# A change to a kernel

A Trainium2 kernel in raw Bass. Each change is traced through the code before it is run; then its result is given, and at the end why.

## The kernel

This version passes the check below. Parts that the changes do not touch are left out, as marked.

~~~python
from contextlib import ExitStack
import concourse.bass as bass
from concourse import mybir
F32 = mybir.dt.float32
F32R = mybir.dt.float32r
F32R_LOST = (1 << 12) - 1
I32 = mybir.dt.int32
AXIS_X = mybir.AxisListType.X
ALU = mybir.AluOpType
ACT = mybir.ActivationFunctionType
P = 128
EPS = 1e-5
LN2 = 0.6931471805599453
DEN_SHIFT = 31
EXP_SET = "natural_log_exp_and_others"
SILU_SET = "silu_and_others"
TM_K, TM_V, TM_R, DECAY, FIRST, LN_G, LN_B, XW, XU = range(9)
N_VEC = 9
def decoder_layer(nc, x, ctx_t, wk_t, wv_t, wr_t, wo_t, vecs_in, gate_t, up_t, down_t, ffn_scales, down_s, out):
    B, T, D = x.shape
    I = gate_t.shape[1]
    C = D // P
    TB = T // P
    NI = I // P
    HALF = T // 2
    HB = HALF // P
    NU = 2 * NI
    NB = 4
    A_STEPS = ["stat1", "turn1", "mix_k", "mix_v", "kv0", "mix_r", "kv1", "front0"]
    for c in range(C):
        A_STEPS += [f"back{c}"] + [f"kv{c + 2}"] * (c + 2 < C) + [f"r{2 * c - 4}", f"r{2 * c - 3}"] * (c + 2 >= C)
        A_STEPS += [f"part{c}"] + [f"front{c + 1}"] * (c + 1 < C) + [f"fin{c}"]
    A_STEPS += ["turn2", "stat2", "return2", "rw", "wo"]
    A_STEPS += [f"x1_{t}" for t in range(TB)] + ["stat3", "turn3", "xfront0"]
    for c in range(C):
        A_STEPS += [f"xback{c}"] + [f"xpart{c}"] + [f"xfront{c + 1}"] * (c + 1 < C) + [f"xfin{c}"]
    A_STEPS += ["y"] + [f"xf_{t}" for t in range(TB)] + ["stat4", "turn4", "z4"]
    uses = []
    for s in A_STEPS:
        if s in ("turn1", "turn2", "return2", "wo", "turn3", "y", "turn4"):
            uses += [(s, c) for c in range(C)]
        elif s[:2] == "kv":
            uses += [("k", int(s[2:])), ("v", int(s[2:]))]
        elif s in [f"r{c}" for c in range(C)]:
            uses.append(("r", int(s[1:])))
    USES = len(uses)
    assert C == TB == NB and USES % NB == 0
    def use(s, c):
        return uses.index((s, c))
    ctx = ExitStack()
    with ctx:
        def sb(name, *shape, dt=F32):
            return ctx.enter_context(nc.sbuf_tensor("t_" + name, [P, *shape], dt))
        wk, wv, wr, wo = (sb(n, C, D) for n in ("wk", "wv", "wr", "wo"))
        gate, up = sb("gate", C, I, dt=F32R), sb("up", C, I, dt=F32R)
        down = sb("down", NI, D, dt=F32R)
# ... lines 57 to 59 left out
        ident = sb("ident", P)
# ... lines 61 to 68 left out
        xf = sb("xf", TB, D)
# ... lines 70 to 74 left out
        z4h, z4l = sb("z4h", C, T, dt=F32R), sb("z4l", C, T, dt=F32R)
# ... lines 76 to 90 left out
        low_bits = otile[:, :, :].bitcast(I32)
        ctxt = mixv
        wkv = zt
        bank = [ctx.enter_context(nc.psum_tensor(f"bank{j}", [P, T], F32)) for j in range(NB)]
        gu = [ctx.enter_context(nc.psum_tensor(f"gu{j}", [P, 2, HALF], F32)) for j in range(2)]
        dacc = [ctx.enter_context(nc.psum_tensor(f"dacc{j}", [P, D], F32)) for j in range(HB)]
        per, head = {}, {}
        def sem(name, count, before=0):
            s = ctx.enter_context(nc.semaphore(name))
            per[s.name], head[s.name] = count, before
            return s
        x_in, ctx_in = sem("x_in", 16), sem("ctx_in", 16)
        filled = sem("filled", USES)
        stat_done, aggr_done = sem("stat_done", 4 * TB), sem("aggr_done", 4 * TB)
        veps_done, rstd_done = sem("veps_done", 4), sem("rstd_done", 4)
        nmr_done = sem("nmr_done", 1)
        z_done = sem("z_done", 3 * TB)
        zn_done = sem("zn_done", TB)
        zt_done = sem("zt_done", C)
        diff_done = sem("diff_done", C)
        mix_done = sem("mix_done", 3 * C)
# ... lines 112 to 115 left out
        ks_done, xexp_done = sem("ks_done", C), sem("xexp_done", 2 * C)
# ... lines 117 to 120 left out
        num_done, den_done = sem("num_done", 2 * C), sem("den_done", 2 * C)
        log_done, rec_done = sem("log_done", 2 * C), sem("rec_done", 2 * C)
        refine_done = sem("refine_done", 4 * C)
        wkv_done = sem("wkv_done", 2 * C)
        lnt_done, rw_done = sem("lnt_done", C), sem("rw_done", C)
        x1_done, xf_done = sem("x1_done", TB), sem("xf_done", TB)
        z4h_done, z4l_done = sem("z4h_done", C), sem("z4l_done", C)
        hh_done, hl_done = sem("hh_done", NU), sem("hl_done", NU)
        gu_filled = [sem(f"gu_filled{j}", NU // 2) for j in range(2)]
        silu_done, h_done, downed = sem("silu_done", NU), sem("h_done", NU), sem("downed", NU)
        oscaled = sem("oscaled", TB)
        o_done = sem("o_done", TB)
        stored = [sem(f"stored{j}", 16 * TB // 2, 16) for j in range(2)]
        vec_in = sem("vec_in", 0)
        raw_in = {n: sem(f"{n}_raw", 0) for n in ("gate", "up", "down")}
        bits_done, inexact_done, summed, general_done = (
            sem("bits_done", 0), sem("inexact_done", 0), sem("summed", 0), sem("general_done", 0))
        w_in = {n: sem(f"{n}_in", 0) for n in ("wr", "wk", "wv", "wo", "gate", "up", "down")}
        ident_done, const_done, pre_act, pre_dve = (
            sem("ident_done", 0), sem("const_done", 0), sem("pre_act", 0), sem("pre_dve", 0))
        def need(eng, s, b, k):
            v = b * per[s.name] + k + head[s.name]
            if isinstance(v, int) and v <= 0:
                return
            eng.wait_ge(s, v)
        def need_filled(eng, b, s, c):
            need(eng, filled, b, use(s, c) + 1)
        READ = {"turn1": zt_done, "r": tanh_done, "k": gap_done, "v": newv_done, "turn2": zn_done,
                "return2": lnt_done, "wo": x1_done, "turn3": ks_done, "y": xf_done, "turn4": z4l_done}
        def need_drained(eng, b, s, c):
            n = use(s, c)
            before, k = uses[n - NB]
            need(eng, READ[before], b if n >= NB else b - 1, k + 1)
        AHEAD = {"stat1": 2, "back0": 1, "back1": 1, "back2": 1, "back3": 1, "turn2": 1, "stat2": 2, "return2": 2, "stat3": 3,
                 "xback0": 1, "xfin0": 1, "xfin1": 2, "xfin2": 2, "xfin3": 2}
        def ffn_unit(u):
            steps = [f"up{v}" for v in range(2)] + ["silu0"] if u == 0 else []
            steps += [f"prod{u}"] + ([f"rest{u - 1}"] if u else []) + [f"high{u}"]
            steps += [f"silu{u + 1}"] if u + 1 < NU else []
            steps += [f"up{u + 2}"] if u + 2 < NU else []
            steps += [f"down{u - 1}"] if u else []
            if u == NI:
                steps += ["out0"]
            if u == NU - 1:
                steps += [f"rest{u}", f"down{u}", "out1"]
            return steps
        F_STEPS = [s for u in range(NU) for s in ffn_unit(u)]
        def overlapped():
            steps, u = [], 0
            for s in A_STEPS:
                for _ in range(AHEAD.get(s, 0)):
                    steps += ffn_unit(u)
                    u += 1
                steps.append(s)
            assert u == NU
            return steps
        ORDER_AF = overlapped()
        def run_first(step):
            for s in A_STEPS:
                step(s, 0, None)
                if s == "turn3":
                    step("weigh", 0, None)
                if s == "y":
                    step("flag", 0, None)
        def run_rest(eng, step):
            with eng.Fori(1, B) as b:
                for s in ORDER_AF:
                    step(s, b, b - 1)
            for s in F_STEPS:
                step(s, None, B - 1)
        def run(eng, step):
            run_first(step)
            run_rest(eng, step)
        block = ctx.enter_context(nc.Block())
        @block.sync
        def _(sp):
            sp.dma_start(vecs[:, :, :], vecs_in.rearrange("p (n c) -> p n c", c=C)).then_inc(vec_in, 16)
            def load_x(b):
                need(sp, xf_done, b, 0)
                src = x[b, :, :] if isinstance(b, int) else x[bass.ds(b, 1), :, :].rearrange("a t d -> (a t) d")
                sp.dma_start(xres[:, :, :], src.rearrange("(n p) d -> p n d", p=P)).then_inc(x_in, 16)
            def load_ctx(b):
                need_filled(sp, b, "v", C - 1)
                src = ctx_t[b, :, :] if isinstance(b, int) else ctx_t[bass.ds(b, 1), :, :].rearrange("a d t -> (a d) t")
                sp.dma_start(ctxt[:, :, :], src.rearrange("(c p) t -> p c t", p=P)).then_inc(ctx_in, 16)
            load_x(0)
            for name, tile, src in (("wk", wk, wk_t), ("wv", wv, wv_t), ("wr", wr, wr_t), ("wo", wo, wo_t)):
                sp.dma_start(tile[:, :, :], src.rearrange("(c p) e -> p c e", p=P)).then_inc(w_in[name], 16)
            sp.dma_start(fsc[:, :, :], ffn_scales.rearrange("p (n i) -> p n i", i=NI)).then_inc(stored[0], 16)
            sp.dma_start(dsb[:, :], down_s.to_broadcast([P, D])).then_inc(stored[1], 16)
            ffn_w = (("gate", gate, gate_t), ("up", up, up_t), ("down", down, down_t))
            raw = {n: nc.dram_tensor(f"{n}_words", src.shape, F32, kind="Internal").ap() for n, _, src in ffn_w}
            for name, _, src in ffn_w:
                sp.dma_start(raw[name], src).then_inc(raw_in[name], 16)
            for name, tile, _ in ffn_w:
                sp.wait_ge(raw_in[name], 16)
                sp.dma_start(tile[:, :, :].bitcast(F32), raw[name].rearrange("(c p) i -> p c i", p=P)).then_inc(w_in[name], 16)
            def step(s, b, f):
                if s == "stat1" and not (isinstance(b, int) and b == 0):
                    load_x(b)
                if s == "back3":
                    load_ctx(b)
                if s.startswith("out"):
                    for j in range(HB):
                        n = int(s[3:]) * HB + j
                        need(sp, o_done, f, n + 1)
                        dst = out[f, :, :] if isinstance(f, int) else out[bass.ds(f, 1), :, :].rearrange("a t d -> (a t) d")
                        sp.dma_start(dst[n * P:(n + 1) * P, :], otile[:, n % 2, :]).then_inc(stored[n % 2], 16)
            run(sp, step)
            for j in range(2):
                need(sp, stored[j], B, 0)
        @block.gpsimd
        def _(pool):
            pool.memset(ident[:, :], 0.0).then_inc(ident_done, 1)
            pool.wait_ge(ident_done, 1)
            pool.affine_select(out=ident[:, :], in_=ident[:, :], compare_op=ALU.not_equal, fill=1.0,
                               base=0, pattern=[[-1, P]], channel_multiplier=1).then_inc(ident_done, 1)
            pool.memset(mhalf[:, :], -0.5).then_inc(ident_done, 1)
            pool.wait_ge(ident_done, 3)
            def step(s, b, f):
                if s.startswith("stat"):
                    k = int(s[4:])
                    need(pool, veps_done, b, k)
                    pool.tensor_tensor(rstd[:, :], veps[:, :], mhalf[:, :], ALU.pow).then_inc(rstd_done, 1)
            run(pool, step)
        @block.tensor
        def _(pe):
            pe.wait_ge(ident_done, 2)
            def turn(b, s, src, shift, made, before):
                for k in range(NB):
                    need(pe, made, b, before + k + 1)
                    for m in range(NB):
                        if k == 0:
                            need_drained(pe, b, s, m)
                        at = shift + m * P
                        done = pe.transpose(bank[m][:, k * P:(k + 1) * P], src[:, k, at:at + P], ident[:, :])
                        if k == NB - 1:
                            done.then_inc(filled, 1)
            def project(b, s, w, c, src):
                need_drained(pe, b, s, c)
                for k in range(C):
                    last = pe.matmul(bank[use(s, c) % NB][:, :], w[:, k, c * P:(c + 1) * P], src[:, k, :],
                                     start=(k == 0), stop=(k == C - 1))
                last.then_inc(filled, 1)
            def down_unit(u, f, exact):
                hf, i = divmod(u, NI)
                need(pe, hh_done, f, u + 1)
                need(pe, hl_done, f, u + 1)
                if i == 0 and hf:
                    need(pe, oscaled, f, hf * HB)
                for j in range(HB):
                    for part in (hh, hl):
                        last = pe.matmul(dacc[j][:, :], as_read(part[:, u % 3, j * P:(j + 1) * P], exact),
                                         as_read(down[:, i, :], exact), start=(i == 0 and part is hh),
                                         stop=(i == NI - 1 and part is hl))
                last.then_inc(downed, 1)
            def as_read(ap, exact):
                return ap if exact else ap.bitcast(F32)
            def step(s, b, f):
                first = isinstance(b, int) and b == 0
                if s in ("turn1", "turn3", "turn4"):
                    turn(b, s, z, 0, z_done, {"turn1": 0, "turn3": TB, "turn4": 2 * TB}[s])
                elif s.startswith("r") and s[1:].isdigit():
                    c = int(s[1:])
                    if c == 0:
                        if first:
                            pe.wait_ge(w_in["wr"], 16)
                        need(pe, mix_done, b, 3 * C)
                    project(b, "r", wr, c, z)
                elif s.startswith("kv"):
                    c = int(s[2:])
                    if first and c == 0:
                        pe.wait_ge(w_in["wk"], 16)
                    if c == 0:
                        need(pe, mix_done, b, C)
                    project(b, "k", wk, c, mixk)
                    if first and c == 0:
                        pe.wait_ge(w_in["wv"], 16)
                    if c == 0:
                        need(pe, mix_done, b, 2 * C)
                    project(b, "v", wv, c, mixv)
                elif s == "turn2":
                    turn(b, s, wkv, 1, wkv_done, 0)
                elif s == "return2":
                    turn(b, s, z, 0, zn_done, 0)
                elif s == "wo":
                    if first:
                        pe.wait_ge(w_in["wo"], 16)
                    need(pe, rw_done, b, C)
                    for m in range(TB):
                        need_drained(pe, b, s, m)
                        for k in range(C):
                            last = pe.matmul(bank[m][:, :], mixk[:, k, m * P:(m + 1) * P], wo[:, k, :],
                                             start=(k == 0), stop=(k == C - 1))
                        last.then_inc(filled, 1)
                elif s == "y":
                    turn(b, s, wkv, 1, wkv_done, C)
                elif s == "flag":
                    pe.wait_ge(inexact_done, 1)
                    pe.matmul(gu[0][0:1, 0, 0:1], inexact[:, :], ones[:, :], start=True, stop=True).then_inc(summed, 1)
            def ffn_step(s, f, exact):
                if s.startswith("up"):
                    u = int(s[2:])
                    hf, i = divmod(u, NI)
                    if u == 0:
                        need(pe, z4h_done, f, C)
                        need(pe, z4l_done, f, C)
                    if u >= 2:
                        need(pe, h_done, f, u - 1)
                    for side, w in enumerate((gate, up)):
                        for k in range(C):
                            for part in (z4h, z4l):
                                last = pe.matmul(gu[u % 2][:, side, :], as_read(w[:, k, i * P:(i + 1) * P], exact),
                                                 as_read(part[:, k, hf * HALF:(hf + 1) * HALF], exact),
                                                 start=(k == 0 and part is z4h), stop=(k == C - 1 and part is z4l))
                    last.then_inc(gu_filled[u % 2], 1)
                elif s.startswith("down"):
# ... lines 338 to 346 left out
        def _(act):
            loaded = []
            def table(name):
                if loaded[-1:] != [name]:
                    act.preload_act_table_set(name)
                    loaded.append(name)
            table(EXP_SET)
            act.wait_ge(vec_in, 16)
            act.wait_ge(pre_dve, 1)
            act.activation(ew[:, :], ew[:, :], ACT.Exp).then_inc(pre_act, 1)
            act.activation(keep[:, :], keep[:, :], ACT.Exp).then_inc(pre_act, 1)
            act.activation(s_old[:, :], s_old[:, :], ACT.Exp, scale=-1.0).then_inc(pre_act, 1)
            act.wait_ge(stored[0], 16)
            def split_h(u, f):
                need(act, h_done, f, u + 1)
                if u >= 3:
                    need(act, downed, f, u - 2)
                act.activation(hh[:, u % 3, :], h[:, u % 3, :], ACT.Copy).then_inc(hh_done, 1)
            def step(s, b, f):
                if s == "stat1":
                    table(EXP_SET)
                elif s == "turn1":
                    for c in range(C):
                        need_filled(act, b, s, c)
                        act.activation(zt[:, c, 1:], bank[c][:, :], ACT.Copy).then_inc(zt_done, 1)
                elif s.startswith("r") and s[1:].isdigit():
                    c = int(s[1:])
                    table(SILU_SET)
                    need_filled(act, b, "r", c)
                    act.activation(tanh_r[:, c, :], bank[use("r", c) % NB][:, :], ACT.Tanh, scale=0.5).then_inc(tanh_done, 1)
                elif s.startswith("front"):
                    c = int(s[5:])
# ... lines 379 to 396 left out
                elif s == "rw":
                    for c in range(C):
                        need_filled(act, b, "return2", c)
                        act.activation(mixk[:, c, :], bank[c][:, :], ACT.Identity, scale=half_g[:, c:c + 1],
                                       bias=half_b[:, c:c + 1]).then_inc(lnt_done, 1)
                elif s.startswith("xfront"):
                    c = int(s[6:])
# ... lines 404 to 407 left out
                elif s.startswith("xpart"):
                    c = int(s[5:])
                    table(EXP_SET)
                    need(act, den_done, b, C + c + 1)
                    act.activation(slot[:, c % 2, 1, :], slot[:, c % 2, 3, :], ACT.Ln).then_inc(log_done, 1)
                    need(act, log_done, b, C + c + 1)
                    act.activation(slot[:, c % 2, 1, :], slot[:, c % 2, 1, :], ACT.Exp, scale=-1.0).then_inc(rec_done, 1)
                elif s == "z4":
                    table(EXP_SET)
                    for c in range(C):
                        need_filled(act, b, "turn4", c)
                        act.activation(z4h[:, c, :], bank[c][:, :], ACT.Copy).then_inc(z4h_done, 1)
                elif s.startswith("silu"):
                    u = int(s[4:])
                    table(SILU_SET)
                    need(act, gu_filled[u % 2], f, u // 2 + 1)
                    act.activation(silu[:, u % 2, :], gu[u % 2][:, 0, :], ACT.Silu,
                                   scale=fsc[:, 0, u % NI:u % NI + 1]).then_inc(silu_done, 1)
                elif s.startswith("high"):
                    split_h(int(s[4:]), f)
            run(act, step)
        @block.vector
        def _(dve):
            dve.memset(zt[:, :, 0:1], 0.0)
            dve.memset(pmax[:, 0:1], -1e38)
            dve.memset(num_st[:, 0:1], 0.0)
            dve.memset(den_st[:, 0:1], 0.0)
# ... lines 435 to 441 left out
            dve.tensor_scalar(neg_wp[:, :], vecs[:, XW, :], 0.0, -1.0, ALU.max, ALU.mult).then_inc(const_done, 1)
            dve.tensor_scalar(keep[:, :], vecs[:, XW, :], 0.0, None, ALU.min).then_inc(const_done, 1)
            dve.wait_ge(const_done, 4)
            dve.tensor_tensor(bonus[:, :], vecs[:, XU, :], neg_wp[:, :], ALU.subtract).then_inc(const_done, 1)
            dve.wait_ge(const_done, 5)
            dve.tensor_scalar(ew[:, :], vecs[:, DECAY, :], 88.0, None, ALU.min)
            dve.tensor_scalar(c_new[:, :], bonus[:, :], 0.0, None, ALU.min)
            dve.tensor_scalar(half_g[:, :], vecs[:, LN_G, :], 0.5, None, ALU.mult)
            dve.tensor_scalar(half_b[:, :], vecs[:, LN_B, :], 0.5, None, ALU.mult)
            dve.tensor_scalar(s_old[:, :], bonus[:, :], 0.0, None, ALU.max).then_inc(pre_dve, 1)
            dve.wait_ge(pre_act, 3)
            dve.tensor_scalar(nw[:, :], ew[:, :], -1.0, None, ALU.mult).then_inc(const_done, 1)
            dve.wait_ge(const_done, 6)
            dve.wait_ge(stored[0], 16)
            dve.wait_ge(stored[1], 16)
            def token_stats(t, tile):
                dve.bn_stats(stats[:, t, :], tile).then_inc(stat_done, 1)
            def finish_stats(b, k):
                need(dve, stat_done, b, (k + 1) * TB)
                dve.memset(scrap[:, 0:1], 0.0)
                for t in range(TB):
                    dve.bn_aggr(mv[:, t, :], stats[:, t, :]).then_inc(aggr_done, 1)
                need(dve, aggr_done, b, (k + 1) * TB)
                dve.tensor_scalar(veps[:, :], mv[:, :, 1], EPS, None, ALU.add).then_inc(veps_done, 1)
                need(dve, rstd_done, b, k + 1)
            def normalise(b, k, src):
                for t in range(TB):
                    dve.tensor_scalar(z[:, t, :], src[:, t, :], mv[:, t, 0:1], rstd[:, t:t + 1],
                                      ALU.subtract, ALU.mult).then_inc(z_done, 1)
            def refine(b, c, r, num, den):
                sl = slot[:, c % 2]
                need(dve, rec_done, b, r + 1)
                dve.tensor_tensor(sl[:, den, :], sl[:, den, :], sl[:, 1, :], ALU.mult).then_inc(refine_done, 1)
                dve.tensor_tensor(sl[:, num, :], sl[:, num, :], sl[:, 1, :], ALU.mult).then_inc(refine_done, 1)
                need(dve, refine_done, b, 2 * r + 2)
                dve.scalar_tensor_tensor(out=wkv[:, c, 1:], in0=sl[:, den, :], scalar=2.0, in1=sl[:, num, :],
                                         op0=ALU.subtract, op1=ALU.mult, reverse0=True).then_inc(wkv_done, 1)
            def mix(b, tm, dst):
                for c in range(C):
                    need(dve, diff_done, b, c + 1)
                    dve.scalar_tensor_tensor(out=dst[:, c, :], in0=slot[:, 0, c, :], scalar=vecs[:, tm, c:c + 1],
                                             in1=zt[:, c, 0:T], op0=ALU.mult, op1=ALU.add).then_inc(mix_done, 1)
            def rest_h(u, f):
                need(dve, hh_done, f, u + 1)
                dve.tensor_tensor(hl[:, u % 3, :], h[:, u % 3, :], hh[:, u % 3, :].bitcast(F32),
                                  ALU.subtract).then_inc(hl_done, 1)
            def step(s, b, f):
                if s == "stat1":
                    need(dve, x_in, b, 16)
                    for t in range(TB):
                        token_stats(t, xres[:, t, :])
                    finish_stats(b, 0)
                    need_filled(dve, b - 1, "turn4", C - 1)
                    normalise(b, 0, xres)
                elif s == "mix_k":
                    for c in range(C):
                        need(dve, zt_done, b, c + 1)
                        dve.tensor_tensor(slot[:, 0, c, :], zt[:, c, 1:], zt[:, c, 0:T], ALU.subtract).then_inc(diff_done, 1)
                    mix(b, TM_K, mixk)
# ... lines 501 to 504 left out
                elif s.startswith("front"):
# ... lines 506 to 515 left out
                    dve.tensor_scalar(sl[:, 0, :], gap[:, :], nw[:, c:c + 1], 0.0, ALU.add, ALU.max).then_inc(arg_done, 1)
                    dve.tensor_scalar(sl[:, 1, :], gap[:, :], ew[:, c:c + 1], None, ALU.min).then_inc(arg_done, 1)
                    dve.tensor_scalar(sl[:, 2, :], gap[:, :], first, 0.0, ALU.subtract, ALU.min).then_inc(arg_done, 1)
                    dve.tensor_scalar(sl[:, 3, :], gap[:, :], first, 0.0, ALU.subtract, ALU.max).then_inc(arg_done, 1)
# ... lines 520 to 545 left out
                    need(dve, num_done, b, c + 1)
                    refine(b, c, c, 2, 0)
                elif s == "stat2":
                    for t in range(TB):
                        need_filled(dve, b, "turn2", t)
                        token_stats(t, bank[t][:, :])
                    finish_stats(b, 1)
                    dve.scalar_tensor_tensor(out=nmr[:, :], in0=mv[:, :, 0], scalar=-1.0, in1=rstd[:, :],
                                             op0=ALU.mult, op1=ALU.mult).then_inc(nmr_done, 1)
                elif s == "rw":
                    for c in range(C):
                        need(dve, lnt_done, b, c + 1)
                        dve.scalar_tensor_tensor(out=mixk[:, c, :], in0=tanh_r[:, c, :], scalar=1.0, in1=mixk[:, c, :],
                                                 op0=ALU.add, op1=ALU.mult).then_inc(rw_done, 1)
                elif s.startswith("x1_"):
                    t = int(s[3:])
                    need_filled(dve, b, "wo", t)
                    dve.tensor_tensor(xres[:, t, :], bank[t][:, :], xres[:, t, :], ALU.add).then_inc(x1_done, 1)
                    need(dve, x1_done, b, t + 1)
                    token_stats(t, xres[:, t, :])
                elif s == "stat3":
                    finish_stats(b, 2)
                    normalise(b, 2, xres)
                elif s.startswith("xfront"):
                    c = int(s[6:])
                    need_filled(dve, b, "turn3", c)
                    dve.memset(slot[:, c % 2, 1, 0:1], 1.0).then_inc(one_done, 1)
                    dve.scalar_tensor_tensor(out=slot[:, c % 2, 0, :], in0=ramp[:, :], scalar=neg_wp[:, c:c + 1],
                                             in1=bank[c][:, :], op0=ALU.mult, op1=ALU.add).then_inc(ks_done, 1)
                elif s.startswith("xback"):
                    c = int(s[5:])
# ... lines 577 to 597 left out
                elif s.startswith("xfin"):
                    c = int(s[4:])
                    need(dve, num_done, b, C + c + 1)
                    refine(b, c, C + c, 2, 3)
                elif s.startswith("xf_"):
                    t = int(s[3:])
                    if t == 0 and f is not None:
                        need(dve, o_done, f, TB)
                    need_filled(dve, b, "y", t)
                    dve.tensor_tensor(xf[:, t, :], bank[t][:, :], xres[:, t, :], ALU.add).then_inc(xf_done, 1)
                    need(dve, xf_done, b, t + 1)
                    token_stats(t, xf[:, t, :])
                elif s == "stat4":
                    finish_stats(b, 3)
                    normalise(b, 3, xf)
                elif s == "z4":
                    for c in range(C):
                        need(dve, z4h_done, b, c + 1)
                        dve.tensor_tensor(z4l[:, c, :], bank[c][:, :], z4h[:, c, :].bitcast(F32),
                                          ALU.subtract).then_inc(z4l_done, 1)
                elif s.startswith("prod"):
                    u = int(s[4:])
                    need(dve, silu_done, f, u + 1)
                    if u >= 3:
                        need(dve, hl_done, f, u - 2)
                    dve.scalar_tensor_tensor(out=h[:, u % 3, :], in0=gu[u % 2][:, 1, :],
                                             scalar=fsc[:, 1, u % NI:u % NI + 1], in1=silu[:, u % 2, :],
                                             op0=ALU.mult, op1=ALU.mult).then_inc(h_done, 1)
                elif s.startswith("rest"):
                    rest_h(int(s[4:]), f)
                elif s == "weigh":
                    n = 0
                    for name, tile in (("gate", gate), ("up", up), ("down", down)):
                        dve.wait_ge(w_in[name], 16)
                        words = tile[:, :, :].bitcast(I32).rearrange("p a b -> p (a b)")
                        for k in range(0, C * I, D):
                            if n < 2:
                                dve.tensor_scalar(low_bits[:, n % 2, :], words[:, k:k + D], F32R_LOST, None,
                                                  ALU.bitwise_and).then_inc(bits_done, 1)
                            else:
                                dve.wait_ge(bits_done, n - 1)
                                dve.tensor_tensor(low_bits[:, n % 2, :], low_bits[:, n % 2, :], words[:, k:k + D],
                                                  ALU.bitwise_or).then_inc(bits_done, 1)
                            n += 1
                    dve.wait_ge(bits_done, n)
                    dve.tensor_tensor(low_bits[:, 0, :], low_bits[:, 0, :], low_bits[:, 1, :],
                                      ALU.bitwise_or).then_inc(bits_done, 1)
                    dve.wait_ge(bits_done, n + 1)
                    dve.tensor_scalar(low_bits[:, 0, :], low_bits[:, 0, :], F32R_LOST, None,
                                      ALU.bitwise_and).then_inc(bits_done, 1)
                    dve.wait_ge(bits_done, n + 2)
                    dve.reduce_max(inexact[:, :], low_bits[:, 0, :], AXIS_X).then_inc(inexact_done, 1)
                elif s == "flag":
                    dve.wait_ge(summed, 1)
                    dve.tensor_scalar(general[0:1, :], gu[0][0:1, 0, 0:1], 0.0, None, ALU.is_gt).then_inc(general_done, 1)
                elif s.startswith("out"):
                    hf = int(s[3:])
                    need(dve, downed, f, (hf + 1) * NI)
                    for j in range(HB):
                        n = hf * HB + j
                        need(dve, stored[n % 2], f, 16 * (n // 2))
                        dve.tensor_tensor(otile[:, n % 2, :], dacc[j][:, :], dsb[:, :], ALU.mult).then_inc(oscaled, 1)
                        need(dve, oscaled, f, n + 1)
                        dve.tensor_tensor(otile[:, n % 2, :], otile[:, n % 2, :], xf[:, n, :], ALU.add).then_inc(o_done, 1)
            run(dve, step)
def kernel(**inputs):
# ... lines 664 to 667 left out
    def columns(v):
        return _np.asarray(v).reshape(-1, P).T
    def turned(w):
        return _np.ascontiguousarray(_np.asarray(w).T)
# ... lines 672 to 689 left out
    args = [nc.dram_tensor("in_" + n, a.shape, _mybir.dt.from_np(a.dtype), kind="ExternalInput").ap() for n, a in arrays.items()]
    out = nc.dram_tensor("out", arrays["x"].shape, _mybir.dt.float32, kind="ExternalOutput").ap()
# ... lines 692 to 695 left out
~~~

## The check

Each version is built for the chip and then run in the instruction-level simulator with its race detector on. The run must end, and the outputs must be finite and agree with the reference within bounds. A version can fail by a data race, a semaphore race, a deadlock, NaN or inf, wrong values, a read of memory that it has not written, or a refusal by the build. The simulator fills memory that was never written with NaN and refuses most reads of bytes that still belong to an earlier tile. The race detector takes semaphore waits and drains, with what follows from them, as order. Queue order serves between TensorE's matmuls and transposes, except in the row-tile case below; on another engine it does not order a compute instruction's write after an earlier compute instruction's read, whatever the distance. It also counts as data races, when nothing orders them, two engines on one PSUM bank and 32-partition quadrant, reads included; two matmuls from different row tiles of one tiling mode into one bank and quadrant; and two Pool instructions in which different Q7 cores both read or both write the same 16 partitions, the cores being counted from each operand's start partition. A wait on an engine's compute instruction covers its earlier compute instructions. Most reads of SBUF or PSUM bytes last written under another tensor's name are refused, padding included.

## Change 1, to the kernel above

~~~diff
--- before.py
+++ after.py
@@ -34,11 +34,15 @@
     A_STEPS += [f"x1_{t}" for t in range(TB)] + ["stat3", "turn3", "xfront0"]
     for c in range(C):
         A_STEPS += [f"xback{c}"] + [f"xpart{c}"] + [f"xfront{c + 1}"] * (c + 1 < C) + [f"xfin{c}"]
-    A_STEPS += ["y"] + [f"xf_{t}" for t in range(TB)] + ["stat4", "turn4", "z4"]
+    A_STEPS += ["y"]
+    for hf in range(2):
+        A_STEPS += [f"xf_{t}" for t in range(hf * HB, hf * HB + HB)] + [f"{s}_{hf}" for s in ("stat4", "turn4", "z4")]
     uses = []
     for s in A_STEPS:
-        if s in ("turn1", "turn2", "return2", "wo", "turn3", "y", "turn4"):
+        if s in ("turn1", "turn2", "return2", "wo", "turn3", "y"):
             uses += [(s, c) for c in range(C)]
+        elif s.startswith("turn4"):
+            uses += [(s, j) for j in range(C // 2)]
         elif s[:2] == "kv":
             uses += [("k", int(s[2:])), ("v", int(s[2:]))]
         elif s in [f"r{c}" for c in range(C)]:
@@ -102,7 +106,7 @@
         x_in, ctx_in = sem("x_in", 16), sem("ctx_in", 16)
         filled = sem("filled", USES)
         stat_done, aggr_done = sem("stat_done", 4 * TB), sem("aggr_done", 4 * TB)
-        veps_done, rstd_done = sem("veps_done", 4), sem("rstd_done", 4)
+        veps_done, rstd_done = sem("veps_done", 5), sem("rstd_done", 5)
         nmr_done = sem("nmr_done", 1)
         z_done = sem("z_done", 3 * TB)
         zn_done = sem("zn_done", TB)
@@ -145,14 +149,22 @@
             eng.wait_ge(s, v)
         def need_filled(eng, b, s, c):
             need(eng, filled, b, use(s, c) + 1)
+        def halves(s, j):
+            return bank[use(s, j) % NB][:, :].rearrange("p (c t) -> p c t", c=2)
         READ = {"turn1": zt_done, "r": tanh_done, "k": gap_done, "v": newv_done, "turn2": zn_done,
-                "return2": lnt_done, "wo": x1_done, "turn3": ks_done, "y": xf_done, "turn4": z4l_done}
+                "return2": lnt_done, "wo": x1_done, "turn3": ks_done, "y": xf_done,
+                "turn4_0": z4l_done, "turn4_1": z4l_done}
         def need_drained(eng, b, s, c):
             n = use(s, c)
             before, k = uses[n - NB]
+            if before == "turn4_1":
+                k += C // 2
             need(eng, READ[before], b if n >= NB else b - 1, k + 1)
         AHEAD = {"stat1": 2, "back0": 1, "back1": 1, "back2": 1, "back3": 1, "turn2": 1, "stat2": 2, "return2": 2, "stat3": 3,
                  "xback0": 1, "xfin0": 1, "xfin1": 2, "xfin2": 2, "xfin3": 2}
+        WEIGHED = 3
+        LOOKS = [f"weigh{n}" for n in range(0, 3 * NI, WEIGHED)] + ["weigh", "flag"]
+        FIRST_AHEAD = {"xfront0": LOOKS[:-1], "xf_0": LOOKS[-1:]}
         def ffn_unit(u):
             steps = [f"up{v}" for v in range(2)] + ["silu0"] if u == 0 else []
             steps += [f"prod{u}"] + ([f"rest{u - 1}"] if u else []) + [f"high{u}"]
@@ -177,11 +189,9 @@
         ORDER_AF = overlapped()
         def run_first(step):
             for s in A_STEPS:
+                for look in FIRST_AHEAD.get(s, ()):
+                    step(look, 0, None)
                 step(s, 0, None)
-                if s == "turn3":
-                    step("weigh", 0, None)
-                if s == "y":
-                    step("flag", 0, None)
         def run_rest(eng, step):
             with eng.Fori(1, B) as b:
                 for s in ORDER_AF:
@@ -239,7 +249,7 @@
             pool.wait_ge(ident_done, 3)
             def step(s, b, f):
                 if s.startswith("stat"):
-                    k = int(s[4:])
+                    k = ["stat1", "stat2", "stat3", "stat4_0", "stat4_1"].index(s) + 1
                     need(pool, veps_done, b, k)
                     pool.tensor_tensor(rstd[:, :], veps[:, :], mhalf[:, :], ALU.pow).then_inc(rstd_done, 1)
             run(pool, step)
@@ -278,8 +288,19 @@
                 return ap if exact else ap.bitcast(F32)
             def step(s, b, f):
                 first = isinstance(b, int) and b == 0
-                if s in ("turn1", "turn3", "turn4"):
-                    turn(b, s, z, 0, z_done, {"turn1": 0, "turn3": TB, "turn4": 2 * TB}[s])
+                if s in ("turn1", "turn3"):
+                    turn(b, s, z, 0, z_done, TB * (s == "turn3"))
+                elif s.startswith("turn4"):
+                    hf = int(s[-1])
+                    for k in range(HB):
+                        need(pe, z_done, b, 2 * TB + hf * HB + k + 1)
+                        for m in range(C):
+                            if k == 0 and m % 2 == 0:
+                                need_drained(pe, b, s, m // 2)
+                            to = halves(s, m // 2)[:, m % 2, k * P:(k + 1) * P]
+                            done = pe.transpose(to, z[:, hf * HB + k, m * P:(m + 1) * P], ident[:, :])
+                            if k == HB - 1 and m % 2:
+                                done.then_inc(filled, 1)
                 elif s.startswith("r") and s[1:].isdigit():
                     c = int(s[1:])
                     if c == 0:
@@ -322,9 +343,9 @@
                 if s.startswith("up"):
                     u = int(s[2:])
                     hf, i = divmod(u, NI)
-                    if u == 0:
-                        need(pe, z4h_done, f, C)
-                        need(pe, z4l_done, f, C)
+                    if i == 0:
+                        need(pe, z4h_done, f, (hf + 1) * C // 2)
+                        need(pe, z4l_done, f, (hf + 1) * C // 2)
                     if u >= 2:
                         need(pe, h_done, f, u - 1)
                     for side, w in enumerate((gate, up)):
@@ -356,7 +377,6 @@
             act.activation(ew[:, :], ew[:, :], ACT.Exp).then_inc(pre_act, 1)
             act.activation(keep[:, :], keep[:, :], ACT.Exp).then_inc(pre_act, 1)
             act.activation(s_old[:, :], s_old[:, :], ACT.Exp, scale=-1.0).then_inc(pre_act, 1)
-            act.wait_ge(stored[0], 16)
             def split_h(u, f):
                 need(act, h_done, f, u + 1)
                 if u >= 3:
@@ -412,11 +432,12 @@
                     act.activation(slot[:, c % 2, 1, :], slot[:, c % 2, 3, :], ACT.Ln).then_inc(log_done, 1)
                     need(act, log_done, b, C + c + 1)
                     act.activation(slot[:, c % 2, 1, :], slot[:, c % 2, 1, :], ACT.Exp, scale=-1.0).then_inc(rec_done, 1)
-                elif s == "z4":
-                    table(EXP_SET)
-                    for c in range(C):
-                        need_filled(act, b, "turn4", c)
-                        act.activation(z4h[:, c, :], bank[c][:, :], ACT.Copy).then_inc(z4h_done, 1)
+                elif s.startswith("z4"):
+                    hf = int(s[-1])
+                    tokens = slice(hf * HALF, (hf + 1) * HALF)
+                    for j in range(C // 2):
+                        need_filled(act, b, f"turn4_{hf}", j)
+                        act.activation(z4h[:, 2 * j:2 * j + 2, tokens], halves(f"turn4_{hf}", j), ACT.Copy).then_inc(z4h_done, 1)
                 elif s.startswith("silu"):
                     u = int(s[4:])
                     table(SILU_SET)
@@ -425,6 +446,8 @@
                                    scale=fsc[:, 0, u % NI:u % NI + 1]).then_inc(silu_done, 1)
                 elif s.startswith("high"):
                     split_h(int(s[4:]), f)
+                elif s == "flag":
+                    act.wait_ge(stored[0], 16)
             run(act, step)
         @block.vector
         def _(dve):
@@ -452,20 +475,18 @@
             dve.wait_ge(pre_act, 3)
             dve.tensor_scalar(nw[:, :], ew[:, :], -1.0, None, ALU.mult).then_inc(const_done, 1)
             dve.wait_ge(const_done, 6)
-            dve.wait_ge(stored[0], 16)
-            dve.wait_ge(stored[1], 16)
             def token_stats(t, tile):
                 dve.bn_stats(stats[:, t, :], tile).then_inc(stat_done, 1)
-            def finish_stats(b, k):
-                need(dve, stat_done, b, (k + 1) * TB)
+            def finish_stats(b, k, before, blocks=range(TB)):
+                need(dve, stat_done, b, before + len(blocks))
                 dve.memset(scrap[:, 0:1], 0.0)
-                for t in range(TB):
+                for t in blocks:
                     dve.bn_aggr(mv[:, t, :], stats[:, t, :]).then_inc(aggr_done, 1)
-                need(dve, aggr_done, b, (k + 1) * TB)
+                need(dve, aggr_done, b, before + len(blocks))
                 dve.tensor_scalar(veps[:, :], mv[:, :, 1], EPS, None, ALU.add).then_inc(veps_done, 1)
                 need(dve, rstd_done, b, k + 1)
-            def normalise(b, k, src):
-                for t in range(TB):
+            def normalise(b, k, src, blocks=range(TB)):
+                for t in blocks:
                     dve.tensor_scalar(z[:, t, :], src[:, t, :], mv[:, t, 0:1], rstd[:, t:t + 1],
                                       ALU.subtract, ALU.mult).then_inc(z_done, 1)
             def refine(b, c, r, num, den):
@@ -490,8 +511,8 @@
                     need(dve, x_in, b, 16)
                     for t in range(TB):
                         token_stats(t, xres[:, t, :])
-                    finish_stats(b, 0)
-                    need_filled(dve, b - 1, "turn4", C - 1)
+                    finish_stats(b, 0, 0)
+                    need_filled(dve, b - 1, "turn4_1", C // 2 - 1)
                     normalise(b, 0, xres)
                 elif s == "mix_k":
                     for c in range(C):
@@ -549,7 +570,7 @@
                     for t in range(TB):
                         need_filled(dve, b, "turn2", t)
                         token_stats(t, bank[t][:, :])
-                    finish_stats(b, 1)
+                    finish_stats(b, 1, TB)
                     dve.scalar_tensor_tensor(out=nmr[:, :], in0=mv[:, :, 0], scalar=-1.0, in1=rstd[:, :],
                                              op0=ALU.mult, op1=ALU.mult).then_inc(nmr_done, 1)
                 elif s == "rw":
@@ -564,7 +585,7 @@
                     need(dve, x1_done, b, t + 1)
                     token_stats(t, xres[:, t, :])
                 elif s == "stat3":
-                    finish_stats(b, 2)
+                    finish_stats(b, 2, 2 * TB)
                     normalise(b, 2, xres)
                 elif s.startswith("xfront"):
                     c = int(s[6:])
@@ -601,19 +622,24 @@
                     refine(b, c, C + c, 2, 3)
                 elif s.startswith("xf_"):
                     t = int(s[3:])
-                    if t == 0 and f is not None:
-                        need(dve, o_done, f, TB)
+                    if f is not None:
+                        need(dve, o_done, f, t + 1)
                     need_filled(dve, b, "y", t)
                     dve.tensor_tensor(xf[:, t, :], bank[t][:, :], xres[:, t, :], ALU.add).then_inc(xf_done, 1)
                     need(dve, xf_done, b, t + 1)
                     token_stats(t, xf[:, t, :])
-                elif s == "stat4":
-                    finish_stats(b, 3)
-                    normalise(b, 3, xf)
-                elif s == "z4":
-                    for c in range(C):
-                        need(dve, z4h_done, b, c + 1)
-                        dve.tensor_tensor(z4l[:, c, :], bank[c][:, :], z4h[:, c, :].bitcast(F32),
+                elif s.startswith("stat4"):
+                    hf = int(s[-1])
+                    blocks = range(hf * HB, hf * HB + HB)
+                    finish_stats(b, 3 + hf, 3 * TB + hf * HB, blocks)
+                    normalise(b, 3, xf, blocks)
+                elif s.startswith("z4"):
+                    hf = int(s[-1])
+                    tokens = slice(hf * HALF, (hf + 1) * HALF)
+                    for j in range(C // 2):
+                        need(dve, z4h_done, b, hf * C // 2 + j + 1)
+                        part = z4h[:, 2 * j:2 * j + 2, tokens].bitcast(F32)
+                        dve.tensor_tensor(z4l[:, 2 * j:2 * j + 2, tokens], halves(f"turn4_{hf}", j), part,
                                           ALU.subtract).then_inc(z4l_done, 1)
                 elif s.startswith("prod"):
                     u = int(s[4:])
@@ -625,20 +651,22 @@
                                              op0=ALU.mult, op1=ALU.mult).then_inc(h_done, 1)
                 elif s.startswith("rest"):
                     rest_h(int(s[4:]), f)
+                elif s.startswith("weigh") and s[5:]:
+                    for n in range(int(s[5:]), int(s[5:]) + WEIGHED):
+                        name, tile = (("gate", gate), ("up", up), ("down", down))[n // NI]
+                        if n % NI == 0:
+                            dve.wait_ge(w_in[name], 16)
+                        k = n % NI * D
+                        words = tile[:, :, :].bitcast(I32).rearrange("p a b -> p (a b)")[:, k:k + D]
+                        if n < 2:
+                            dve.tensor_scalar(low_bits[:, n % 2, :], words, F32R_LOST, None,
+                                              ALU.bitwise_and).then_inc(bits_done, 1)
+                        else:
+                            dve.wait_ge(bits_done, n - 1)
+                            dve.tensor_tensor(low_bits[:, n % 2, :], low_bits[:, n % 2, :], words,
+                                              ALU.bitwise_or).then_inc(bits_done, 1)
                 elif s == "weigh":
-                    n = 0
-                    for name, tile in (("gate", gate), ("up", up), ("down", down)):
-                        dve.wait_ge(w_in[name], 16)
-                        words = tile[:, :, :].bitcast(I32).rearrange("p a b -> p (a b)")
-                        for k in range(0, C * I, D):
-                            if n < 2:
-                                dve.tensor_scalar(low_bits[:, n % 2, :], words[:, k:k + D], F32R_LOST, None,
-                                                  ALU.bitwise_and).then_inc(bits_done, 1)
-                            else:
-                                dve.wait_ge(bits_done, n - 1)
-                                dve.tensor_tensor(low_bits[:, n % 2, :], low_bits[:, n % 2, :], words[:, k:k + D],
-                                                  ALU.bitwise_or).then_inc(bits_done, 1)
-                            n += 1
+                    n = 3 * NI
                     dve.wait_ge(bits_done, n)
                     dve.tensor_tensor(low_bits[:, 0, :], low_bits[:, 0, :], low_bits[:, 1, :],
                                       ALU.bitwise_or).then_inc(bits_done, 1)
@@ -648,6 +676,8 @@
                     dve.wait_ge(bits_done, n + 2)
                     dve.reduce_max(inexact[:, :], low_bits[:, 0, :], AXIS_X).then_inc(inexact_done, 1)
                 elif s == "flag":
+                    dve.wait_ge(stored[0], 16)
+                    dve.wait_ge(stored[1], 16)
                     dve.wait_ge(summed, 1)
                     dve.tensor_scalar(general[0:1, :], gu[0][0:1, 0, 0:1], 0.0, None, ALU.is_gt).then_inc(general_done, 1)
                 elif s.startswith("out"):
~~~

### Trace

1. Hunks in order.
 - `A_STEPS`: the tail becomes y, xf_0, xf_1, stat4_0, turn4_0, z4_0, xf_2, xf_3, stat4_1, turn4_1, z4_1. `uses` gives two entries to each turn4 half.
 - `veps_done` and `rstd_done` go to 5 per batch.
 - `halves`, `READ` and `need_drained` cover the turn4 halves.
 - `LOOKS`, `FIRST_AHEAD` and `run_first`: weigh is cut into pieces ahead of xfront0, and flag goes ahead of xf_0.
 - Pool: k comes from a list of five stat names.
 - PE: turn4 packs two chunks per bank; the `up` waits move to `i == 0`.
 - ACT: `stored[0]` wait moves to flag; z4 is halved and loses `table(EXP_SET)`.
 - DVE: the `stored` waits move to flag; `finish_stats` and `normalise` take block ranges; `xf_` waits on `o_done` per block; z4l is halved; weigh is split.

2. Sizes. C = TB = NB = 4, so D = T = 512, HALF = 256, HB = 2. The AHEAD values add to 2+4+1+2+2+3+1+1+2+2+2 = 22 = NU, so NI = 11 and I = 1408. No AHEAD key was renamed, so `assert u == NU` holds.

3. Do the bank numbers still match? uses: turn1 0-3, kv and r 4-15, turn2 16-19, return2 20-23, wo 24-27, turn3 28-31, y 32-35, turn4_0 36-37, turn4_1 38-39. USES stays 40. turn4_0 takes banks 0 and 1, turn4_1 banks 2 and 3. For n=36 the earlier use is ("y",0), so PE waits `xf_done` 1; n=37 waits 2; n=38 and 39 wait 3 and 4. Those are the DVE reads of exactly those banks. Next batch, turn1 m=0..3 looks back at turn4_0 j=0,1 and turn4_1 j=0,1, giving z4l counts 1, 2, 3, 4 through `k += C // 2`. At b=0 these are 1-4 .. 4-4, all at most 0, and are skipped.

4. PE turn4. k=0: m=0 waits for bank 0 and writes columns 0:128; m=1 writes 256:384; m=2 and m=3 do the same in bank 1. k=1 writes 128:256 and 384:512, and m=1 and m=3 increment `filled`. Every column of a bank is written before its count, and the two counts arrive in the order 37, 38. The transposes do not accumulate across instructions, and an operand stays within one 2 KiB bank. The z waits are 8+1, 8+2, then 8+3, 8+4, matching two `normalise` instructions per half.

5. Statistics. stat_done per batch: 4, 8, 12, then 14 after xf_1 and 16 after xf_3. `before + len(blocks)` gives 4, 8, 12, 12+2, 14+2. `aggr_done` follows the same numbers. `need(dve, rstd_done, b, k + 1)` gives 1, 2, 3, 4, 5, and Pool's list gives the same.

6. In stat4_0, veps reads all of `mv[:, :, 1]`, with blocks 2 and 3 left from stat3. Are they written, and can stat4_1 overwrite under the read? They were written by stat3's `bn_aggr`. stat4_1's `bn_aggr` follows the `rstd_done` wait, which Pool raises after `veps_done`, so the read is finished.

7. Pool rewrites the whole `rstd` for stat4_1 while DVE's first half of `normalise` read `rstd[:, 0:2]`. Pool waits `veps_done` 5, raised by a DVE instruction issued after those reads; the check lets that wait cover earlier DVE instructions. veps itself is rewritten after DVE waited for rstd 4. Ordered.

8. z: the stat4_0 write needs turn3's reads finished, and xfront3 waited `need_filled` on turn3. stat4_1 writes blocks 2-3, while turn4_0 reads blocks 0-1: disjoint. The next stat1 waits for use 39, the last turn4 bank; at b=0 the value is -40+40 = 0 and is skipped.

9. xf overwrite: `out` reads `xf[:, n, :]` and raises `o_done` n+1; `xf_t` waits t+1. Same block, enough. out1 sits in unit 21, ahead of xfin3, so DVE has issued it already. No stall.

10. z4h and z4l. ACT writes `[P,2,256]` from a `[P,2,256]` PSUM view; DVE reads the same view after `z4h_done` hf*2+j+1. Same-bank ACT and DVE reads are therefore ordered. Counts per batch are still 4. `up` at u=0 waits 2 and reads tokens 0:256; u=11 waits 4 and reads 256:512. up0 can overlap z4_1's writes, but those touch columns 256:512 of each chunk, so no byte is shared. Overwriting batch f's values: ACT's silu waits covered every `gu_filled`, and DVE's prod followed `silu_done`, so all `up` reads are over.

11. Removed `table(EXP_SET)`. Could a silu or exp run under the wrong set? After run_first the last name is EXP, so unit 0's silu0 in the loop body emits a SILU load. At the body's end, units 20 and 21 ahead of xfin3 leave SILU (silu21 is in unit 20), and z4's Copy needs no change: the Trainium skill puts copy in every set as filler. F_STEPS then begins with silu0 with no load, and SILU is active after at least one trip. B is not printed, but the loop from 1 to B is the structure of the kernel. On each further trip the body's own SILU load runs.

12. Moved `stored` waits. fsc is read by silu and prod, dsb by out; all printed reads are in FFN units, after run_first, hence after flag on ACT and DVE. Can a later store meet the wait of 16? The first store needs `o_done`, which needs the FFN work of both engines after their flags. No. SP's loads before `run` depend on no engine, so flag cannot block for ever.

13. Weigh: range(0,33,3) makes 11 pieces, n from 0 to 32. n=11 (piece 9) and n=22 (piece 21) wait for up and down. Slices k = n%11*512 end at 5632 = 4*1408 = 11*512. n≥2 waits n-1, so write n-2 to the slot is done; the tail waits 33, 34, 35. PE's flag matmul in gu[0] is read by DVE's flag before z4l is counted, and up0 waits for z4l.

14. Deadlock along the tail: DVE z4_0 waits ACT, ACT waits turn4_0, PE waits z and xf counts 1-2, all raised earlier on DVE. xf_2 needs y, already issued on PE, and in the loop `o_done` 3 from out1, already issued on DVE. No cycle. Name matching: "xf_0" does not match xfront, and "weigh0" is tested with `s[5:]`. Parts of the kernel and of step are left out, and nothing is concluded from them.

15. Weighing. No fault was found. The riskiest access is up0 reading half of z4h and z4l while the second half is written; `need(pe, z4h_done, f, (hf + 1) * C // 2)`, its z4l twin and the disjoint `tokens` slice close it. The rewritten rstd is closed by Pool's `need(pool, veps_done, b, k)`. The forecast is that the version passes.

Verdict before the run: it passes the check (chance of passing: 88 in 100).

### Result

The version passed the check.

## Why change 1 passed

A near version deadlocked:

~~~text
DeadlockException: Deadlock detected!
simulate(): machine quiescent with 38 timeline(s) still parked — deadlock:
  core 0 I-156: parked on SemWait { wait: SyncWait { sync_type: semaphore, id: 105, ant_name: Some("veps_done"), wait_mode: sem_ge_imm, wait_value: Some(5), wait_reg: None }, receive_overhead_ns: 35 }
  core 0 I-3310: parked on SemWait { wait: SyncWait { sync_type: semaphore, id: 102, ant_name: Some("filled"), wait_mode: sem_ge_imm, wait_value: Some(37), wait_reg: None }, receive_overhead_ns: 8 }
[cut]
~~~

From that version to this one (the hunks that bear on the fault; 4 others are left out):

~~~diff
--- before.py
+++ after.py
@@ -40,6 +40,8 @@
     uses = []
     for s in A_STEPS:
-        if s in ("turn1", "turn2", "return2", "wo", "turn3", "y", "turn4_0", "turn4_1"):
+        if s in ("turn1", "turn2", "return2", "wo", "turn3", "y"):
             uses += [(s, c) for c in range(C)]
+        elif s.startswith("turn4"):
+            uses += [(s, j) for j in range(C // 2)]
         elif s[:2] == "kv":
             uses += [("k", int(s[2:])), ("v", int(s[2:]))]
@@ -148,4 +150,6 @@
         def need_filled(eng, b, s, c):
             need(eng, filled, b, use(s, c) + 1)
+        def halves(s, j):
+            return bank[use(s, j) % NB][:, :].rearrange("p (c t) -> p c t", c=2)
         READ = {"turn1": zt_done, "r": tanh_done, "k": gap_done, "v": newv_done, "turn2": zn_done,
                 "return2": lnt_done, "wo": x1_done, "turn3": ks_done, "y": xf_done,
@@ -253,13 +257,13 @@
         def _(pe):
             pe.wait_ge(ident_done, 2)
-            def turn(b, s, src, shift, made, before, rows=range(NB)):
-                for k in rows:
+            def turn(b, s, src, shift, made, before):
+                for k in range(NB):
                     need(pe, made, b, before + k + 1)
                     for m in range(NB):
-                        if k == rows[0]:
+                        if k == 0:
                             need_drained(pe, b, s, m)
                         at = shift + m * P
                         done = pe.transpose(bank[m][:, k * P:(k + 1) * P], src[:, k, at:at + P], ident[:, :])
-                        if k == rows[-1]:
+                        if k == NB - 1:
                             done.then_inc(filled, 1)
             def project(b, s, w, c, src):
@@ -289,5 +293,13 @@
                 elif s.startswith("turn4"):
                     hf = int(s[-1])
-                    turn(b, s, z, 0, z_done, 2 * TB, range(hf * HB, hf * HB + HB))
+                    for k in range(HB):
+                        need(pe, z_done, b, 2 * TB + hf * HB + k + 1)
+                        for m in range(C):
+                            if k == 0 and m % 2 == 0:
+                                need_drained(pe, b, s, m // 2)
+                            to = halves(s, m // 2)[:, m % 2, k * P:(k + 1) * P]
+                            done = pe.transpose(to, z[:, hf * HB + k, m * P:(m + 1) * P], ident[:, :])
+                            if k == HB - 1 and m % 2:
+                                done.then_inc(filled, 1)
                 elif s.startswith("r") and s[1:].isdigit():
                     c = int(s[1:])
@@ -424,7 +436,7 @@
                     hf = int(s[-1])
                     tokens = slice(hf * HALF, (hf + 1) * HALF)
-                    for c in range(C):
-                        need_filled(act, b, f"turn4_{hf}", c)
-                        act.activation(z4h[:, c, tokens], bank[c][:, tokens], ACT.Copy).then_inc(z4h_done, 1)
+                    for j in range(C // 2):
+                        need_filled(act, b, f"turn4_{hf}", j)
+                        act.activation(z4h[:, 2 * j:2 * j + 2, tokens], halves(f"turn4_{hf}", j), ACT.Copy).then_inc(z4h_done, 1)
                 elif s.startswith("silu"):
                     u = int(s[4:])
@@ -625,7 +637,8 @@
                     hf = int(s[-1])
                     tokens = slice(hf * HALF, (hf + 1) * HALF)
-                    for c in range(C):
-                        need(dve, z4h_done, b, hf * C + c + 1)
-                        dve.tensor_tensor(z4l[:, c, tokens], bank[c][:, tokens], z4h[:, c, tokens].bitcast(F32),
+                    for j in range(C // 2):
+                        need(dve, z4h_done, b, hf * C // 2 + j + 1)
+                        part = z4h[:, 2 * j:2 * j + 2, tokens].bitcast(F32)
+                        dve.tensor_tensor(z4l[:, 2 * j:2 * j + 2, tokens], halves(f"turn4_{hf}", j), part,
                                           ALU.subtract).then_inc(z4l_done, 1)
                 elif s.startswith("prod"):
~~~

The riskiest place is splitting the tail so that xf_2 and xf_3 come after z4_0 on DVE. turn4_0 may then wait only for reads of y's banks that precede z4_0. Here `uses += [(s, j) for j in range(C // 2)]` gives turn4_0 uses 36 and 37. Through `uses[n - NB]`, PE waits for `xf_done` 1 and 2, which are already raised. `halves` packs two chunks into each of banks 0 and 1. turn4_1 takes banks 2 and 3, after xf_2 and xf_3.

In the near version turn4_0 had four uses, 36 to 39. At its first row `need_drained` ran for m = 0 to 3, so PE needed `xf_done` 3 before bank 2. `filled` rises only on the last row, so it stopped at 36. ACT's z4_0 needs `filled` 37, DVE's z4_0 needs ACT's `z4h_done`, and xf_2, which would raise `xf_done` to 3, stands behind it on DVE. That is a cycle.

The message shows the `filled` wait at 37 (likely ACT) and `veps_done` at 5 (likely Pool, waiting for stat4_1). The PE and DVE waits are not printed. The rule comes from the code: each engine issues in step order, and a wait must not need work queued behind a waiter on it.

On a chip. No chip run of this version is shown, and a pass in the simulator leaves that open.

The trace in hindsight. Step 3 decided it: turn4_0 "takes banks 0 and 1", so uses 36 and 37 wait for `xf_done` 1 and 2. Step 14 then rules out the cycle, since xf_0 and xf_1 precede z4_0 on DVE. Step 15 names another access as the riskiest, but the bank waits were already closed. The pass settles, for the simulator, the overlap of up0 with z4_1 and the `rstd` rewrite at the batch count that was tested. Nothing shown says that the simulator tells a wrong table set from a right one, so the table load rests on the argument of step 11. Step 14 says that parts are left out and rests nothing on them.

To carry over. When a phase is split so that its first half must finish before an engine starts the second, recount each bank's drain wait for that half, and check that every count it needs is raised before the first half's own consumer on that engine.
